# A change to a kernel

A Trainium2 kernel in raw Bass. Each change is traced through the code before it is run; then its result is given, and at the end why.

## The inputs

From the reference program:

~~~python
kernel_name = 'mk_seq_preln_d1_jaxref_r8_9dc5e4'
~~~

The reference program's inputs, by name, type and shape:

~~~text
L0_attn_x: float32 [4, 1024, 128]
L0_attn_Wq: float32 [1024, 128]
L0_attn_Wk: float32 [1024, 128]
L0_attn_Wv: float32 [1024, 128]
L0_attn_Wo: float32 [128, 1024]
L0_attn_bo: float32 [128]
L0_ffn_w_gate: float32 [352, 128]
L0_ffn_w_up: float32 [352, 128]
L0_ffn_w_down: float32 [128, 352]
~~~

## The kernel

This version passes the check below. Parts that the changes do not touch are left out, as marked.

~~~python
import math
from contextlib import ExitStack
import concourse.bass as bass
from concourse import mybir
F32 = mybir.dt.float32
F32R = mybir.dt.float32r
BF16 = mybir.dt.bfloat16
F16 = mybir.dt.float16
U32 = mybir.dt.uint32
ALU = mybir.AluOpType
ACT = mybir.ActivationFunctionType
AX = mybir.AxisListType
P = 128
B, N, DIM = 4, 1024, 128
HEADS, DH = 16, 64
FF = 352
PAIRS = HEADS // 2
NPAIR = B * PAIRS
TILES = B * N // P
TB = N // P
HALF = N // 2
JT = N // P
IT = HALF // P
SLOTS = JT
QB = 16
FFC = [(0, 128), (128, 128), (256, 96)]
SCALE = float(DH) ** -0.5
LN_EPS = 1e-5
SM_EPS = 1e-10
LIFT = 64.0
# ... lines 31 to 50 stand in the diff
AT_H_BEGIN, AT_H = ((3, 6),), ((0, 0), (0, 4), (1, 0), (1, 4), (1, 6))
AT_LN_STATS, AT_LN_MEAN, AT_LN = ((1, 0), (1, 4)), (1, 6), ((1, 2), (1, 4), (2, 0), (2, 2))
AT_W = ((1, 0), (1, 0), (1, 4), (1, 6), (1, 6), (1, 6))
AT_W2 = ((2, 2), (2, 2), (2, 4), (2, 6), (2, 6), (2, 6))
W_QUANT = ((5, AT_W), (7, AT_W2), (8, AT_W))
AT_W_LIFT = {AT_W: (1, 5), AT_W2: (2, 5)}
AT_X_LIFT, AT_H_LIFT = (3, 5), (0, 5)
# ... lines 58 to 63 stand in the diff
        return
    eng.wait_ge(sem, n)
def flags(r):
    return 2 <= r <= NPAIR + 1, 1 <= r <= NPAIR, r < NPAIR
def ffn_two(r, stage):
    at = r - FIRST_FFN - stage
    return at // 2 if at >= 0 and at % 2 == 0 and at // 2 < TWOS else None
def runs(r, n):
    prev, cur, nxt = flags(r)
    name = JOBS[n][0][0]
    if name in "qkv":
        return nxt
    if name in "to":
        return prev
    if name in "xgu":
        return ffn_two(r, 1) is not None
    if name in "hd":
        return ffn_two(r, 2) is not None
    if name == "n":
        return 2 <= r <= 2 * (B - 1) and r % 2 == 0
    if name == "w":
        return r == W_QUANT[int(JOBS[n][0][1])][0]
    return cur if JOBS[n][ON_PE][0] < 3 else nxt
def job_before(r, n):
    for back in range(2):
        if r - back < 0:
            return None
        for m in reversed(range(n if back == 0 else len(JOBS))):
            if JOBS[m][1] == JOBS[n][1] and runs(r - back, m):
                return m, back
    return None
def job_ready(g, r, n):
# ... lines 96 to 101 stand in the diff
    with ExitStack() as ctx:
        def sb(name, shape, dt=F32):
            return ctx.enter_context(nc.sbuf_tensor(name, shape, dt))
        def psum(name, shape):
            return ctx.enter_context(nc.psum_tensor(name, shape, F32))
        def sem(name):
            return ctx.enter_context(nc.semaphore(name))
        ident = sb("ident", [P, P])
        x2 = sb("x2", [P, B, TB, DIM])
        xT = [sb(f"xT_{part}", [P, B, N], F16) for part in ("high", "low")]
        xn = sb("xn", [P, TB, DIM])
        bo_b = sb("bo_b", [P, DIM])
        eps = sb("ln_eps", [P, TB])
        half = sb("minus_half", [P, TB])
# ... lines 116 to 121 left out
        q_hl = [sb(f"q_hl{n}", [P, N], F16) for n in range(4)]
        q_hm = [sb(f"q_hm{n}", [P, N], F16) for n in range(4)]
        k_hh = [sb(f"k_hh{n}", [P, N], F16) for n in range(4)]
        k_l1 = [sb(f"k_l1{n}", [P, N], F16) for n in range(4)]
        q_parts = [sb(f"q_{part}", [P, N], F16) for part in ("high", "low")]
        k_parts = [sb(f"k_{part}", [P, N], F16) for part in ("high", "low")]
# ... lines 128 to 133 left out
        k_inv = sb("k_inv", [P, PAIRS])
        k_scale = sb("k_scale", [P, PAIRS])
        lift = sb("lift", [P, 1])
# ... lines 137 to 160 stand in the diff
        s_hf = sem("ln_consts_made")
        s_wl = [sem(f"{w}_loaded") for w in ("wq", "wk", "wv", "wo")]
        s_vs = sem("w_scale_step")
        s_kh = sem("wk_half_scaled")
        s_ws = [sem(f"{w}_scaled") for w in ("wq", "wk", "wv", "wo")]
        s_ks = sem("head_scale_step")
# ... lines 167 to 169 left out
        s_we = sem("wT_low_made")
# ... lines 171 to 177 left out
        s_xt = sem("xn_turned")
# ... lines 179 to 181 left out
        s_lo = sem("lo_made")
# ... lines 183 to 187 left out
        s_ob = sem("o_taken")
        s_v = sem("v_made")
        s_lp = sem("p_low_made")
        s_st = sem("scores_t_ready")
        s_ex = sem("exp_done")
        s_sm = sem("scores_ready")
        s_mx = sem("max_taken")
        s_mh = sem("max_row_high_made")
        s_mr = sem("max_row_low_made")
# ... lines 197 to 216 stand in the diff
            if name[0] in "qk":
                return s_lo, 4 * g + (0 if name[0] == "k" else 2) + c + 1
            if name[0] == "v":
                return s_v, 2 * g + c + 1
            if name[0] == "t":
                return s_ot, 2 * (g - 2) + c + 1
            if name[0] == "o":
                return s_x2, 2 * (g - 2) + c + 1
            if name[0] == "n":
                return s_xe, 2 * (g // 2) + c + 1
            if name[0] == "w":
                return ffn.s_we, c + 1
            if name[0] in "xd":
                return ffn.taken[name[0]], ffn_two(g, 1 if name == "x" else 2) + 1
            if name[0] in ffn.taken:
                return ffn.taken[name[0]], 2 * ffn_two(g, 2 if name[0] == "h" else 1) + c + 1
            return s_mr, 4 * (g - 1) + unit + 2
# ... lines 234 to 242 left out
        def _(sp):
# ... lines 244 to 251 left out
            def round_(g, r, q):
                prev, cur, nxt = flags(r)
                def place_max(k):
                    head, half = (k + 1) // 2 % 2, (k + 1) % 2
                    n, u = 2 * (q if k < 3 else 1 - q) + head, (k + 1) % 2
                    wait(sp, s_mr, 4 * (g - 1) + k + 2)
                    for part, rows in enumerate((m_high, m_low)):
                        sp.dma_start(q_hm[n][part:part + 1, half * HALF:(half + 1) * HALF]
                                     .rearrange("a (t i) -> a t i", t=IT), rows[u][:, :]).then_inc(s_md[u], 16)
# ... lines 261 to 264 left out
                if nxt:
                    n = 2 * (1 - q)
                    wait(sp, s_hi, 4 * g + 2)
                    for h in range(2):
                        high = k_parts[0][h * DH:(h + 1) * DH, :]
                        sp.dma_start(k_hh[n + h][0:DH, :], high).then_inc(s_dkh[h], 16)
                        sp.dma_start(k_hh[n + h][DH:P, :], high).then_inc(s_dkh[h], 16)
                    wait(sp, s_lo, 4 * g + 2)
                    for h in range(2):
                        sp.dma_start(k_l1[n + h][DH:P, :], k_parts[1][h * DH:(h + 1) * DH, :]).then_inc(s_dkl[h], 16)
                if cur:
                    place_max(1)
                if nxt:
                    wait(sp, s_hi, 4 * g + 4)
                    for h in range(2):
                        high = q_parts[0][h * DH:(h + 1) * DH, :]
                        sp.dma_start(q_hl[n + h][0:DH, :], high).then_inc(s_dqh[h], 16)
                        if r:
                            sp.dma_start(q_hm[n + h][DH:P, :], high).then_inc(s_dqh[h], 16)
                    wait(sp, s_lo, 4 * g + 4)
                    for h in range(2):
                        sp.dma_start(q_hl[n + h][DH:P, :], q_parts[1][h * DH:(h + 1) * DH, :]).then_inc(s_dql[h], 16)
# ... lines 287 to 295 left out
        def _(pool):
            pool.memset(half[:, :], -0.5).then_inc(s_hf, 1)
# ... lines 298 to 303 left out
            for n in range(4):
                pool.memset(k_l1[n][0:DH, :].bitcast(F32), 0.0).then_inc(s_kz, 1)
            for n in range(4):
                pool.memset(q_hm[n][0:DH, :].bitcast(F32), 0.0).then_inc(s_qz, 1)
            ffn.constants(pool)
            pool.wait_ge(s_hf, 3)
            def root(b):
                pool.wait_ge(s_dl, 3 * b + 3)
                pool.tensor_tensor(var_eps[:, :], mv[:, :, 1], eps[:, :], ALU.add).then_inc(s_rs, 1)
                pool.wait_ge(s_rs, 4 * b + 1)
                pool.tensor_tensor(rstd[:, :], var_eps[:, :], half[:, :], ALU.pow).then_inc(s_rs, 1)
# ... lines 315 to 317 left out
            def bias(b):
                pool.wait_ge(s_xn, 4 * (b + 1))
                pool.tensor_tensor(x2[:, b, :, :], x2[:, b, :, :],
                                   bo_b[:, :].unsqueeze(1).to_broadcast([P, TB, DIM]), ALU.add).then_inc(s_bo, 1)
# ... lines 322 to 337 left out
            bias(0)
            def round_(g, r, q):
                prev, cur, nxt = flags(r)
                for k in range(4):
                    for s in range(SLOTS):
# ... lines 343 to 352 stand in the diff
                            root((r + 1) // 2)
                        if 3 <= r < 2 * B and r % 2 and (k, s) == (3, SLOTS - 1):
                            bias(r // 2)
# ... lines 356 to 367 stand in the diff
        def _(pe):
            pe.wait_ge(s_id, 2)
            def turn_x(bank, b, c):
                pe.wait_ge(s_xn, 4 * b + 2 * c + 2)
                for t in range(4):
                    last = pe.transpose(bank[:, t * P:(t + 1) * P], xn[:, 4 * c + t, :], ident[:, :])
                return last
            def turn_w(m, h, bank):
                for a in range(4):
                    last = pe.transpose(bank[:, a * P:(a + 1) * P], w_raw[:, m, 4 * h + a, :], ident[:, :])
# ... lines 378 to 400 stand in the diff
                return x[:, bass.ds(g // PAIRS, 1), at:at + n].rearrange("p a n -> p (a n)")
            def job(name, g, r, q, n):
# ... lines 403 to 410 stand in the diff
                if name[0] in "qk":
                    for w, a in ((0, 0), (0, 1), (1, 0)):
                        last = pe.matmul(bank[:, :], of_pair(wT[w], "qk".index(name[0]), g), of_batch(xT[a], g, c * HALF, HALF),
                                         start=(w == 0 and a == 0), stop=(w == 1))
                elif name[0] == "v":
# ... lines 416 to 419 left out
                elif name[0] == "t":
                    wait(pe, s_on, 8 * (g - 1) - 2 * (1 - c))
                    for t in range(4):
                        last = pe.transpose(bank[:, t * P:(t + 1) * P], o_n[1 - q][:, 4 * c + t, :], ident[:, :])
# ... lines 424 to 431 left out
                elif name[0] == "w":
                    last = ffn.turn_weights(pe, bank, c, ident)
                elif name[0] in "xguhd":
                    last = ffn.job(pe, name[0], c, bank, ffn_two(r, 2 if name[0] in "hd" else 1), ident)
                else:
                    unit = JOBS[n][ON_PE][0]
                    wait(pe, s_mx, 4 * (4 * (g - 1) + unit + 2))
                    last = pe.transpose(bank[0:IT, 0:P], negm[(unit + 1) % 2][:, :], ident[:, :])
                last.then_inc(mb_ready[JOBS[n][1]], 1)
            def round_(g, r, q):
                prev, cur, nxt = flags(r)
                if r == 1:
# ... lines 444 to 478 stand in the diff
                                wait(pe, s_md[k % 2], 32 * (2 * (g - 1) + k // 2 + 1))
                                if half == 0:
                                    wait(pe, s_dkl[head], 16 * g)
                                    wait(pe, s_dql[head], 16 * g)
                            wait(pe, s_ex, 32 * (g - 1) + slot - 1)
                            pe.matmul(st[s % 2][:, :], k_hh[n][:, s * P:(s + 1) * P],
                                      q_hl[n][:, half * HALF:(half + 1) * HALF], start=True, stop=False)
                            pe.matmul(st[s % 2][:, :], k_l1[n][:, s * P:(s + 1) * P],
                                      q_hm[n][:, half * HALF:(half + 1) * HALF], start=False, stop=True
# ... lines 488 to 519 stand in the diff
                if r == W_QUANT[2][0]:
                    pe.wait_ge(ffn.s_we, 3)
            rounds(pe, round_)
            ffn.tensor(pe, ident)
        @block.scalar
        def _(act):
            def high_x(b, c, bank):
                nc.scalar.activation(xT[0][:, b, c * HALF:(c + 1) * HALF], bank[:, :], ACT.Copy).then_inc(s_xh, 1)
            def high_w(n):
                m, h = W_TURNS[n]
                act.wait_ge(s_wt, n + 1)
                nc.scalar.activation(wT[0][:, m, 4 * h:4 * h + 4, :].rearrange("p a n -> p (a n)"), w_banks[n][:, :],
                                     ACT.Copy).then_inc(s_wh, 1)
            act.wait_ge(s_vs, 5)
            for a in range(PAIRS):
# ... lines 535 to 544 stand in the diff
                cols = slice(c * HALF, (c + 1) * HALF)
                ready = job_ready(g, r, m)
                if name[0] == "q":
                    wait(act, mb_ready[JOBS[m][1]], ready)
                    for h in range(2 * (1 - c)):
                        wait(act, s_dqh[h], 32 * g)
                    nc.scalar.activation(q_parts[0][:, cols], bank[:, :], ACT.Copy).then_inc(s_hi, 1)
                elif name[0] == "k":
                    if g == 0:
                        act.wait_ge(s_ks, 8)
                    wait(act, mb_ready[JOBS[m][1]], ready)
                    for h in range(2 * (1 - c)):
                        wait(act, s_dkh[h], 32 * g)
                    nc.scalar.activation(k_parts[0][:, cols], bank[:, :], ACT.Copy,
                                         scale=k_scale[:, g % PAIRS:g % PAIRS + 1]).then_inc(s_hi, 1)
                elif name[0] == "t":
                    wait(act, mb_ready[JOBS[m][1]], ready)
                    nc.scalar.activation(oT[:, cols], bank[:, :], ACT.Copy).then_inc(s_ot, 1)
                elif name[0] == "v":
                    wait(act, mb_ready[JOBS[m][1]], ready)
                    nc.scalar.activation(v[1 - q][:, 4 * c:4 * c + 4, :, 2:2 + DH],
                                         bank[:, :].rearrange("p (t h d) -> p t h d", t=4, h=2), ACT.Copy).then_inc(s_vh, 1)
                elif name[0] == "n":
                    wait(act, mb_ready[JOBS[m][1]], ready)
                    high_x(r // 2, c, bank)
                elif name[0] == "w":
                    wait(act, mb_ready[JOBS[m][1]], ready)
                    ffn.take_weights(bank, c)
                elif name[0] in "xgh":
                    wait(act, mb_ready[JOBS[m][1]], ready)
                    ffn.take_scalar(name[0], c, bank)
                elif name[0] == "m":
                    wait(act, mb_ready[JOBS[m][1]], ready)
                    nc.scalar.activation(m_high[(JOBS[m][ON_PE][0] + 1) % 2][:, :], bank[0:IT, 0:P],
                                         ACT.Copy, scale=1.0 / MAX_UNIT).then_inc(s_mh, 1)
            def normed(b, c):
                act.wait_ge(s_rs, 4 * b + 4)
                if c == 0:
                    wait(act, s_xe, 2 * b)
                for t in range(2 * c, 2 * c + 2):
# ... lines 585 to 604 stand in the diff
                        if ffn_two(r, 0) is not None and (k, s) == AT_NORM:
# ... lines 606 to 636 stand in the diff
        def _(dve):
            def ln_stats(b, c):
                if c == 0:
# ... lines 640 to 657 left out
            def low_x(b, c, bank):
                high = xT[0][:, b, c * HALF:(c + 1) * HALF]
                dve.wait_ge(s_xh, 2 * b + c + 1)
                nc.vector.tensor_tensor(xT[1][:, b, c * HALF:(c + 1) * HALF], bank[:, :], high, ALU.subtract
                                        ).then_inc(s_xe, 1)
# ... lines 663 to 673 left out
            def scales(a, b, at):
# ... lines 675 to 680 left out
                nc.vector.reciprocal(w_inv[:, a:b, :], w_scale[:, a:b, :]).then_inc(s_vs, 1)
# ... lines 682 to 684 left out
            nc.vector.tensor_tensor(qk_scale[:, :], w_scale[:, 0, :], w_scale[:, 1, :], ALU.mult).then_inc(s_ks, 1)
            for c in range(4):
                ln(0, c)
            def head_tops():
                dve.wait_ge(s_kt, 1)
                nc.vector.tensor_reduce(head_top[:, :], sm_banks[0][0:PAIRS, 0:P].rearrange("a (h d) -> a h d", h=2),
                                        AX.X, ALU.max).then_inc(s_ks, 1)
                dve.wait_ge(s_ks, 2)
                nc.vector.tensor_scalar(head_top[:, :], head_top[:, :], TINY, None, ALU.max).then_inc(s_ks, 1)
                dve.wait_ge(s_ks, 3)
                nc.vector.tensor_tensor(head_diag[:, :, :], ident[0:PAIRS, 0:PAIRS].unsqueeze(1).to_broadcast([PAIRS, 2, PAIRS]),
                                        head_top[:, :].unsqueeze(2).to_broadcast([PAIRS, 2, PAIRS]), ALU.mult).then_inc(s_ks, 1)
            def head_scales():
                dve.wait_ge(s_kt, 2)
                tops = sm_banks[0][:, P:P + 2 * PAIRS].rearrange("p (h a) -> p h a", h=2)
                nc.vector.tensor_scalar(exp_scale[:, :, :], tops, SCALE, None, ALU.mult).then_inc(s_ks, 1)
                for h in range(2):
                    rows = slice(h * DH, (h + 1) * DH)
                    nc.vector.reciprocal(k_inv[rows, :], tops[rows, h, :]).then_inc(s_ks, 1)
                dve.wait_ge(s_ks, 7)
                nc.vector.tensor_tensor(k_scale[:, :], qk_scale[:, :], k_inv[:, :], ALU.mult).then_inc(s_ks, 1)
            def low_w(n):
                m, h = W_TURNS[n]
                dve.wait_ge(s_wh, n + 1)
                nc.vector.tensor_tensor(wT[1][:, m, 4 * h:4 * h + 4, :].rearrange("p a n -> p (a n)"), w_banks[n][:, :],
                                        wT[0][:, m, 4 * h:4 * h + 4, :].rearrange("p a n -> p (a n)"), ALU.subtract
# ... lines 711 to 720 stand in the diff
            def take(name, g, r, q, m):
                bank, c = mb[JOBS[m][1]], int(name[1:] or 0)
                cols = slice(c * HALF, (c + 1) * HALF)
                if name[0] == "q":
# ... lines 725 to 727 left out
                    nc.vector.tensor_tensor(q_parts[1][:, cols], bank[:, :], q_parts[0][:, cols], ALU.subtract
                                            ).then_inc(s_lo, 1)
                elif name[0] == "k":
# ... lines 731 to 733 left out
                    nc.vector.scalar_tensor_tensor(out=k_parts[1][:, cols], in0=bank[:, :],
                                                   scalar=k_scale[:, g % PAIRS:g % PAIRS + 1], in1=k_parts[0][:, cols],
                                                   op0=ALU.mult, op1=ALU.subtract).then_inc(s_lo, 1)
# ... lines 737 to 741 left out
                elif name[0] == "v":
                    part = v[1 - q][:, 4 * c:4 * c + 4, :, :]
                    wait(dve, s_vh, 2 * g + c + 1)
                    nc.vector.tensor_tensor(part[:, :, :, 2 + DH:2 + 2 * DH], bank[:, :].rearrange("p (t h d) -> p t h d", t=4, h=2),
                                            part[:, :, :, 2:2 + DH], ALU.subtract).then_inc(s_v, 1)
                elif name[0] == "n":
                    low_x(r // 2, c, bank)
                elif name[0] in "gud":
                    wait(dve, mb_ready[JOBS[m][1]], job_ready(g, r, m))
                    ffn.take_vector(dve, name[0], c, bank, x2, ffn_two(r, 2 if name == "d" else 1))
                elif name[0] == "o":
                    dst = x2[:, bass.ds((g - 2) // PAIRS, 1), 4 * c:4 * c + 4, :].rearrange("p a t d -> p (a t d)")
                    wait(dve, mb_ready[JOBS[m][1]], job_ready(g, r, m))
                    if r <= 2 or r == FIRST_FFN:
# ... lines 756 to 783 stand in the diff
                            if (k, s) in AT_LN_STATS:
                                ln_stats((r + 1) // 2, AT_LN_STATS.index((k, s)))
                            if (k, s) == AT_LN_MEAN:
                                ln_mean((r + 1) // 2)
                        for n, (at, places) in enumerate(W_QUANT):
                            for part, place in enumerate(places):
                                if r == at and (k, s) == place:
                                    ffn.quant_weights(dve, n, part)
                        ffn.beside_vector(dve, x2, r, (k, s))
                        if r == NPAIR + 1:
                            if (k, s) == (1, 5):
                                dve.wait_ge(s_x2, 2 * NPAIR - 1)
                                ffn.late_stats(dve, x2, 0)
# ... lines 797 to 803 stand in the diff
            rounds(dve, round_)
            ffn.vector(dve, x2)
ALL_BUT_LAST = -1
class Ffn:
    STEPS = 10
    LATE = (TILES - EARLY) // 2
    def __init__(self, nc, sb, sem, st, sm, ob, mb, probs, p_low, xn, ln_small, ln_consts):
        self.nc = nc
        self.gate, self.up, self.turn, self.down = st, sm, ob, mb
# ... lines 813 to 816 left out
        self.eps, self.half, self.minus = ln_consts
# ... lines 818 to 827 left out
        flat, at = xn[:, :, :].rearrange("p t d -> p (t d)"), FF
# ... lines 829 to 845 left out
        self.xn = flat[:, 0:N].rearrange("p (t d) -> p t d", t=TB)
# ... lines 847 to 852 left out
        self.s_we = sem("wT_made")
# ... lines 854 to 862 left out
        self.taken = {"x": self.s_xqT, "g": self.s_ha, "u": self.s_hm, "h": self.s_hT, "d": self.s_fin}
        self.s_xt = sem("late_x_turned")
# ... lines 865 to 871 left out
        self.s_dn = sem("late_down_ready")
# ... lines 873 to 883 left out
    def quant(self, dve, scratch, data, width, at, part=None):
        nc, q = self.nc, self.s_q
        nb = width // QB
        amax, scale, inv = (a[:, 0:nb] for a in scratch[0:3])
# ... lines 888 to 892 left out
        if part in (ALL_BUT_LAST, 0):
            nc.vector.tensor_reduce(amax, blocks(data), AX.X, ALU.max, apply_absolute_value=True).then_inc(q, 1)
            dve.wait_ge(q, at + 1)
            nc.vector.tensor_scalar(scale, amax, 1.0 / 6.0, 1e-12, ALU.mult, ALU.max).then_inc(q, 1)
        if part in (ALL_BUT_LAST, 1):
            dve.wait_ge(q, at + 2)
            nc.vector.tensor_scalar(inv, scale, 1.0 + 2.0 ** -23, None, ALU.mult).then_inc(q, 1)
            dve.wait_ge(q, at + 3)
            nc.vector.reciprocal(inv, inv).then_inc(q, 1)
# ... lines 902 to 906 left out
        if part == ALL_BUT_LAST:
# ... lines 908 to 910 left out
            nc.vector.tensor_tensor(v, v, w, ALU.add).then_inc(q, 1)
            dve.wait_ge(q, at + 8)
            nc.vector.tensor_tensor(v, w, v, ALU.subtract).then_inc(q, 1)
        if part == 3:
            dve.wait_ge(q, at + 7)
            nc.vector.scalar_tensor_tensor(out=v, in0=w, scalar=MAGIC_HALF, in1=v, op0=ALU.max, op1=ALU.add).then_inc(q, 1)
# ... lines 917 to 920 left out
        if part == 5:
            dve.wait_ge(q, at + 9)
            nc.vector.tensor_tensor(blocks(data), blocks(v), spread(scale), ALU.mult).then_inc(q, 1)
    def lift_steps(self, act, width, at):
        w = self.small[4][:, 0:width]
        act.wait_ge(self.s_q, at + 6)
        self.nc.scalar.activation(w, w, ACT.Copy, scale=MAGIC_HALF).then_inc(self.s_q, 1)
    def beside_scalar(self, act, r, here):
        for n, (at, places) in enumerate(W_QUANT):
# ... lines 930 to 946 left out
        for c, (at, m) in enumerate(FFC):
# ... lines 948 to 952 left out
    def take_weights(self, bank, n):
# ... lines 954 to 959 left out
        last.then_inc(self.s_we, 1)
# ... lines 961 to 998 left out
    def root(self, pool, n):
        pool.wait_ge(self.s_st, 2 * n + 2)
        pool.tensor_tensor(self.ve1[:, :], self.mv1[:, :, 1], self.eps[:, 0:2], ALU.add).then_inc(self.s_rt, 1)
        pool.wait_ge(self.s_rt, 4 * n + 1)
        pool.tensor_tensor(self.rs1[:, :], self.ve1[:, :], self.half[:, 0:2], ALU.pow).then_inc(self.s_rt, 1)
# ... lines 1004 to 1006 left out
    def normed(self, act, x2, n):
        x = self.two(x2, n)
        act.wait_ge(self.s_rt, 4 * n + 4)
        for t in range(2):
            last = self.nc.scalar.activation(self.xq[:, t * DIM:(t + 1) * DIM], x[:, t, :], ACT.Identity,
                                             bias=self.nm1[:, t:t + 1], scale=self.rs1[:, t:t + 1])
# ... lines 1013 to 1035 left out
    def take_scalar(self, name, t, bank):
        nc = self.nc
        if name == "x":
            nc.scalar.activation(self.xqT1[:, :], bank[:, 0:2 * P], ACT.Copy).then_inc(self.s_xqT, 1)
        elif name == "g":
            nc.scalar.activation(self.th[:, :], bank[:, 0:FF], ACT.Tanh, scale=0.5).then_inc(self.s_th, 1)
        else:
            m = FFC[2][1]
            nc.scalar.activation(self.hT1[:, t, 0:2, :].rearrange("p c n -> p (c n)"), bank[:, 0:2 * P], ACT.Copy)
            nc.scalar.activation(self.hT1[0:m, t, 2, :], bank[0:m, 2 * P:3 * P], ACT.Copy).then_inc(self.s_hT, 1)
    def take_vector(self, dve, name, t, bank, x2, n):
        nc = self.nc
        if name == "g":
            dve.wait_ge(self.s_th, 2 * n + t + 1)
            nc.vector.scalar_tensor_tensor(out=self.ha[:, :], in0=self.th[:, :], scalar=1.0, in1=bank[:, 0:FF],
                                           op0=ALU.add, op1=ALU.mult).then_inc(self.s_ha, 1)
# ... lines 1052 to 1055 left out
        else:
            x = self.two(x2, n).rearrange("p t d -> p (t d)")
            nc.vector.tensor_tensor(x, x, bank[:, 0:2 * DIM], ALU.add).then_inc(self.s_fin, 1)
# ... lines 1059 to 1080 left out
    def gpsimd(self, pool):
        def root(c):
# ... lines 1083 to 1085 left out
            pool.tensor_tensor(self.ve8[:, tiles], self.mv8[:, tiles, 1], self.eps[:, tiles], ALU.add).then_inc(self.s_rt, 1)
            pool.wait_ge(self.s_rt, n + 1)
            pool.tensor_tensor(self.rs8[:, tiles], self.ve8[:, tiles], self.half[:, tiles], ALU.pow).then_inc(self.s_rt, 1)
# ... lines 1089 to 1102 left out
    def tensor(self, pe, ident):
        def turn_x(c):
            pe.wait_ge(self.s_lq, c + 1)
            for t in range(4):
                last = pe.transpose(self.turn[c][:, t * P:(t + 1) * P], self.xn[:, 4 * c + t, :], ident[:, :])
            last.then_inc(self.s_xt, 1)
# ... lines 1109 to 1115 left out
        def down(i):
# ... lines 1117 to 1121 left out
            for t in range(2):
# ... lines 1123 to 1127 left out
                last.then_inc(self.s_dn, 1)
# ... lines 1129 to 1136 left out
    def scalar(self, act):
        nc = self.nc
        def copy_x(c):
            act.wait_ge(self.s_xt, c + 1)
# ... lines 1141 to 1180 left out
    def vector(self, dve, x2):
        nc = self.nc
        def add(i):
# ... lines 1184 to 1223 left out
~~~

## The check

Each version is built for the chip and then run in the instruction-level simulator with its race detector on. The run must end, and the outputs must be finite and agree with the reference within bounds. A version can fail by a data race, a semaphore race, a deadlock, NaN or inf, wrong values, a read of memory that it has not written, or a refusal by the build. The simulator fills memory that was never written with NaN and refuses most reads of bytes that still belong to an earlier tile.

## Change 1, to the kernel above

~~~diff
--- before.py
+++ after.py
@@ -31,20 +31,21 @@
 MAX_UNIT = 1024.0
 TINY = 2.0 ** -126
 EPS_LIFTED = SM_EPS * math.exp(SCALE * LIFT)
-VC = 1 + 2 * DH
-VL = 1 + DH
-OT = 256
+VC = 1 + DH
 MAGIC_HALF = 1.5 * 2.0 ** 22
 EXPONENT = 0x7F800000
-JOBS = [("k0", 0, (0, 1), (0, 2), (0, 2)), ("m", 1, (0, 1), (0, 2), (0, 2)), ("k1", 1, (0, 3), (0, 4), (0, 4)),
-        ("q0", 0, (0, 5), (0, 6), (0, 6)), ("t0", 0, (0, 7), (1, 0), None), ("m", 0, (1, 1), (1, 2), (1, 2)),
-        ("q1", 1, (1, 1), (1, 2), (1, 2)), ("o0", 0, (1, 3), None, (1, 4)), ("x", 0, (1, 5), (1, 6), None),
-        ("t1", 1, (1, 5), (1, 6), None), ("g0", 0, (1, 7), (2, 0), (2, 2)), ("h0", 0, (1, 7), (2, 0), None),
-        ("w2", 0, (1, 7), (2, 0), None), ("o1", 1, (1, 7), None, (2, 0)), ("m", 1, (2, 1), (2, 2), (2, 2)),
-        ("u0", 1, (2, 3), None, (2, 4)), ("h1", 1, (2, 3), (2, 4), None), ("w0", 1, (2, 3), (2, 4), None),
-        ("v0", 0, (2, 3), (2, 4), (2, 4)), ("g1", 0, (2, 7), (3, 0), (3, 2)), ("d", 0, (2, 7), None, (3, 0)),
-        ("n0", 0, (2, 7), (3, 0), (3, 0)), ("w1", 0, (2, 7), (3, 0), None), ("v1", 1, (2, 7), (3, 0), (3, 0)),
-        ("u1", 1, (3, 1), None, (3, 2)), ("m", 1, (3, 3), (3, 4), (3, 4)), ("n1", 0, (3, 3), (3, 4), (3, 4))]
+MB, X0, X1 = range(3)
+JOBS = [("m", X1, (0, 1), (0, 2), (0, 2)), ("k0", X0, (0, 1), (0, 2), (0, 2)), ("k1", MB, (0, 2), (0, 3), (0, 3)),
+        ("q0", X0, (0, 5), (0, 6), (0, 6)), ("t0", X1, (0, 6), (0, 7), None),
+        ("m", X1, (1, 1), (1, 2), (1, 2)), ("o0", X0, (1, 1), None, (1, 2)), ("q1", MB, (1, 2), (1, 3), (1, 3)),
+        ("t1", X0, (1, 5), (1, 6), None), ("x", MB, (1, 5), (1, 6), None),
+        ("g0", MB, (1, 7), (2, 0), (2, 2)), ("h0", MB, (1, 7), (2, 0), None), ("w2", MB, (1, 7), (2, 0), None),
+        ("m", X1, (2, 1), (2, 2), (2, 2)), ("o1", X0, (2, 1), None, (2, 2)),
+        ("h1", MB, (2, 3), (2, 4), None), ("w0", MB, (2, 3), (2, 4), None),
+        ("u0", X1, (2, 5), None, (2, 6)), ("n0", X0, (2, 5), (2, 6), (2, 6)),
+        ("g1", MB, (2, 7), (3, 0), (3, 2)), ("d", MB, (2, 6), None, (2, 7)), ("w1", MB, (2, 7), (3, 0), None),
+        ("m", X1, (3, 1), (3, 2), (3, 2)), ("u1", X0, (3, 1), None, (3, 2)), ("v0", MB, (3, 3), (3, 4), (3, 4)),
+        ("v1", X0, (3, 5), (3, 6), (3, 6)), ("n1", X1, (3, 5), (3, 6), (3, 6))]
 ON_PE, ON_ACT, ON_DVE = 2, 3, 4
 AT_ROOT, AT_STATS, AT_NORM = (2, 0), (2, 0), (2, 3)
 AT_X, AT_X_END = ((2, 6), (3, 2), (3, 4), (3, 6)), ((0, 0), (1, 0))
@@ -58,6 +59,7 @@
 FIRST_FFN = PAIRS + 1
 EARLY = (B - 1) * TB
 TWOS = EARLY // 2
+VALUES = {1: ((0, 0),), 2: ((0, 1),), 3: ((0, 2),), 4: ((1, 0),), 5: ((0, 3),), 6: ((1, 1),), 7: ((1, 2), (1, 3))}
 W_TURNS = ((1, 0), (0, 0), (2, 0), (2, 1), (1, 1), (0, 1))
 def wait(eng, sem, n):
     if isinstance(n, int) and n <= 0:
@@ -96,6 +98,24 @@
     def of(r, last=len(JOBS)):
         return sum(1 for m in range(last) if JOBS[m][1] == JOBS[n][1] and runs(r, m))
     return sum(of(a) for a in range(r)) + of(r) * (g - r) + of(r, n + 1)
+def has_max(r, k):
+    prev, cur, nxt = flags(r)
+    return cur if k < 2 else nxt
+def job_ahead(r, k, s, bank):
+    for back in range(2):
+        places = [(JOBS[m][ON_PE], m) for m in range(len(JOBS)) if r >= back and JOBS[m][1] == bank and runs(r - back, m)
+                  and (back or JOBS[m][ON_PE] < (k, s))]
+        if places:
+            place, m = max(places)
+            return m, back, (r - back, *place)
+    return None
+def maxima_ahead(r, k, s):
+    for back in range(r + 1):
+        for a in reversed(range(8)):
+            at = (a // 2, 4 * (a % 2))
+            if (back or at <= (k, s)) and has_max(r - back, at[0]):
+                return 4 * (4 * (r - back - 1) + at[0] + 2) + 2 * (a % 2), (r - back, *at)
+    return None
 def jobs_at(engine, r, k, s):
     return [n for n, job in enumerate(JOBS) if job[engine] == (k, s) and runs(r, n)]
 def build(nc, x, wq, wk, wv, wo, bo, w_gate, w_up, w_down, out):
@@ -137,24 +157,24 @@
         w_inv = sb("w_inv", [P, 3, PAIRS])
         wT = [sb(f"wT_{part}", [P, 3, PAIRS, P], F16) for part in ("high", "low")]
         wo_s = sb("wo_s", [P, PAIRS, DIM])
-        v = [sb(f"v{n}", [P, JT, 2, VC + 1], F16) for n in range(2)]
+        v = [sb(f"v{n}", [P, JT, 2, 2 + 2 * DH], F16) for n in range(2)]
         probs = [sb(f"probs{n}", [P, JT, HALF]) for n in range(2)]
         p_low = [sb(f"p_low{n}", [P, JT, HALF], F16) for n in range(2)]
         w_raw = probs[0][:, 0:6, :].rearrange("p a (b d) -> p (a b) d", d=DIM).rearrange("p (m a) d -> p m a d", m=3)
         negm = [sb(f"negm{n}", [P, IT]) for n in range(2)]
         m_high = [sb(f"m_high{n}", [IT, P], F16) for n in range(2)]
         m_low = [sb(f"m_low{n}", [IT, P], F16) for n in range(2)]
-        den = sb("den", [P, 2, 2])
-        rden = sb("rden", [P, 2, 2])
-        oscl = [sb(f"oscl{n}", [P, 2, 2 * DH]) for n in range(2)]
+        den = sb("den", [P, 2, IT])
+        rden = sb("rden", [P, 2, IT])
+        o_raw = [sb(f"o_raw{n}", [P, IT, VC]) for n in range(2)]
         o_n = [sb(f"o_n{n}", [P, TB, 2 * DH]) for n in range(2)]
         oT = sb("oT", [P, N])
         st_pair = psum("st", [P, 2, HALF])
         st = [st_pair[:, n, :] for n in range(2)]
-        sm = psum("sm", [P, 2, 512])
-        sm_banks = [sm[:, n, :] for n in range(2)]
-        ob = [psum(f"ob{n}", [P, 512]) for n in range(2)]
-        mb = [psum(f"mb{n}", [P, 512]) for n in range(2)]
+        sm = psum("sm", [P, 4, 512])
+        sm_banks = [sm[:, n, :] for n in range(4)]
+        ob = psum("ob", [P, 512])
+        mb = [psum("mb", [P, 512]), sm_banks[2], sm_banks[3]]
         s_x = [sem(f"x_loaded{b}") for b in range(B)]
         s_c = sem("consts_loaded")
         s_id = sem("ident_made")
@@ -197,20 +217,19 @@
         s_md = [sem(f"max_rows_placed{n}") for n in range(2)]
         s_pv = sem("pv_done")
         s_on = sem("o_normalised")
-        s_dn = sem("sums_taken")
+        s_dn = sem("sums_made")
         s_nr = sem("norm_step")
         s_ot = sem("oT_made")
         s_x2 = sem("x2_added")
         s_bo = sem("bias_added")
-        mb_ready = [sem(f"mb_ready{n}") for n in range(2)]
+        mb_ready = [sem(f"mb_ready{n}") for n in range(3)]
         s_out = sem("out_written")
-        w_banks = [st[0], st[1], sm_banks[0], sm_banks[1], ob[0], ob[1]]
-        ffn = Ffn(nc, sb, sem, st, sm_banks, ob, mb, probs, p_low, xn,
+        w_banks = [st[0], st[1], st[0], st[1], ob, mb[MB]]
+        ffn = Ffn(nc, sb, sem, st, sm_banks[0:2], sm_banks[2:4], [ob, mb[MB]], probs, p_low, xn,
                   (stats, mv, var_eps, rstd), (eps, half, minus))
-        def output_of(g, q, k, bank):
-            back = 1 if bank == 0 else 2
-            pq, pk = (q, k - back) if k >= back else (1 - q, k + 4 - back)
-            return 2 * (4 * (g - 1) + k - back) + bank, pq, pk // 2, (pk % 2) * IT + 2 * bank
+        def output_of(g, q, k):
+            pq, pk = (q, k - 2) if k >= 2 else (1 - q, k + 2)
+            return 4 * (g - 1) + k - 2, pq, pk // 2, (pk % 2) * IT
         def taken(m, g):
             name, unit = JOBS[m][0], JOBS[m][ON_PE][0]
             c = int(name[1:] or 0)
@@ -343,10 +362,6 @@
                         if cur:
                             wait(pool, s_ex, 32 * (g - 1) + 8 * k + s + 1)
                             low_part(k % 2, s).then_inc(s_lp, 1)
-                        if s == 2 and (prev if k < 2 else cur):
-                            join(g, q, k, 1)
-                        if s == 6 and (prev if k < 1 else cur):
-                            join(g, q, k, 0)
                         if ffn_two(r, 0) is not None and (k, s) == AT_ROOT:
                             ffn.root(pool, ffn_two(r, 0))
                         if 1 <= r < 2 * B - 1 and r % 2 and (k, s) == AT_ROOT:
@@ -356,12 +371,6 @@
             def low_part(b, j):
                 p = probs[b][:, j, :]
                 return pool.tensor_tensor(p_low[b][:, j, :], p, p.bitcast(BF16)[:, 1::2], ALU.subtract)
-            def join(g, q, k, bank):
-                at, pq, head, t = output_of(g, q, k, bank)
-                o = oscl[bank][:, :, :]
-                wait(pool, s_ob, at + 1)
-                pool.tensor_tensor(o_n[pq][:, t:t + 2, head * DH:(head + 1) * DH], o[:, :, 0:DH],
-                                   o[:, :, DH:2 * DH], ALU.add).then_inc(s_on, 1)
             rounds(pool, round_)
             ffn.gpsimd(pool)
         @block.tensor
@@ -378,23 +387,24 @@
                 last.then_inc(s_wt, 1)
             pe.wait_ge(s_ks, 1)
             pe.transpose(sm_banks[0][0:PAIRS, 0:P], qk_scale[:, :], ident[:, :]).then_inc(s_kt, 1)
-            turn_x(mb[0], 0, 0).then_inc(s_xt, 1)
+            turn_x(mb[X0], 0, 0).then_inc(s_xt, 1)
             pe.wait_ge(s_kh, 1)
             turn_w(1, 0, st[0])
-            turn_x(mb[1], 0, 1).then_inc(s_xt, 1)
+            turn_x(mb[MB], 0, 1).then_inc(s_xt, 1)
             pe.wait_ge(s_ks, 4)
             pe.matmul(sm_banks[0][:, P:P + 2 * PAIRS], ones_8[:, :], head_diag[:, :, :].rearrange("c h a -> c (h a)"),
                       start=True, stop=True).then_inc(s_kt, 1)
             pe.wait_ge(s_ws[0], 1)
             turn_w(0, 0, st[1])
             def turn_rest():
-                pe.wait_ge(s_ks, 8)
+                pe.wait_ge(s_we, 2)
                 pe.wait_ge(s_ws[2], 1)
-                turn_w(2, 0, sm_banks[0])
-                turn_w(2, 1, sm_banks[1])
+                turn_w(2, 0, st[0])
+                turn_w(2, 1, st[1])
                 pe.wait_ge(s_ws[1], 1)
-                turn_w(1, 1, ob[0])
-                turn_w(0, 1, ob[1])
+                turn_w(1, 1, ob)
+                wait(pe, s_lo, 4)
+                turn_w(0, 1, mb[MB])
             def of_pair(w, m, g):
                 return w[:, m, bass.ds(g % PAIRS, 1), :].rearrange("p a n -> p (a n)")
             def of_batch(x, g, at, n):
@@ -403,8 +413,13 @@
                 bank = mb[JOBS[n][1]]
                 c = int(name[1:] or 0)
                 before = job_before(r, n)
-                if before is not None:
+                maxima = maxima_ahead(r, *JOBS[n][ON_PE]) if JOBS[n][1] != MB else None
+                if maxima is not None and (before is None or maxima[1] > (r - before[1], *JOBS[before[0]][ON_PE])):
+                    wait(pe, s_mx, maxima[0] + 1)
+                elif before is not None:
                     wait(pe, *taken(before[0], g - before[1]))
+                if r == 0 and name == "v0":
+                    pe.wait_ge(s_we, 6)
                 if r == 0 and name[0] in "kq":
                     pe.wait_ge(s_xe, c + 1)
                     pe.wait_ge(s_we, 1 + "kq".index(name[0]))
@@ -444,35 +459,33 @@
                     pe.wait_ge(s_init, 4)
                     pe.wait_ge(s_k1, 4)
                     pe.wait_ge(s_ws[3], 1)
-                    pe.wait_ge(s_mx, 8)
                 for k in range(4):
                     head, half = k // 2, k % 2
                     unit = 4 * (g - 1) + k
-                    def scores(s):
+                    def scores(d):
                         n = 2 * q + 1 if k < 2 else 2 * (1 - q)
                         h = n % 2
-                        if k % 2 == 0 and s == 1:
+                        if k % 2 == 0 and d == 0:
                             wait(pe, s_dkh[h], 32 * (g + (1 if k else 0)))
                             wait(pe, s_dqh[h], 32 * (g + (1 if k else 0)))
-                        pair = 4 * (unit + 2) + s // 2
-                        if r == 0:
+                        earlier = maxima_ahead(r, k, 4 * d - 1)
+                        for bank in (X0, X1):
+                            last = job_ahead(r, k, 4 * d, bank)
+                            if last is not None and (earlier is None or last[2] >= earlier[1]):
+                                wait(pe, *taken(last[0], g - last[1]))
+                        for a in range(2):
+                            pair = 4 * (unit + 2) + 2 * d + a
                             wait(pe, s_mx, pair - 1)
-                        else:
-                            wait(pe, s_mx, pair)
-                        if r == 0 and pair == 1:
-                            pe.wait_ge(s_we, 6)
-                        banks = st_pair if r == 0 and pair % 2 == 0 else sm
-                        t = half * IT + s // 2
-                        for h, q_rows in enumerate((q_hl[n], q_hm[n])):
-                            rows = slice(h * DH, (h + 1) * DH)
-                            last = pe.matmul(banks[:, h, :], q_rows[rows, t * P:(t + 1) * P],
-                                             k_hh[n][rows, h * 512:(h + 1) * 512], start=True, stop=True)
-                        last.then_inc(s_sm, 2)
+                            t = half * IT + 2 * d + a
+                            for h, q_rows in enumerate((q_hl[n], q_hm[n])):
+                                rows = slice(h * DH, (h + 1) * DH)
+                                last = pe.matmul(sm_banks[2 * (1 - a) + h], q_rows[rows, t * P:(t + 1) * P],
+                                                 k_hh[n][rows, h * 512:(h + 1) * 512], start=True, stop=True)
+                            last.then_inc(s_sm, 2)
                     for s in range(SLOTS):
                         slot = 8 * k + s
-                        has_max = cur if k < 2 else nxt
-                        if has_max and s % 2:
-                            scores(s)
+                        if has_max(r, k) and s % 4 == 0:
+                            scores(s // 4)
                         if cur:
                             n = 2 * q + head
                             if s == 0:
@@ -488,32 +501,32 @@
                                       ).then_inc(s_st, 1)
                         if prev if k == 0 else cur:
                             pq, ph = (1 - q, 1) if k == 0 else (q, (k - 1) // 2)
-                            bank, low, t = s // 4, s // 2 % 2, 2 * (s // 4) + s % 2
-                            if s % 4 == 0:
-                                wait(pe, s_ob, 2 * (unit - 1) + bank - 1)
-                            if k == 1 and s == 0:
-                                wait(pe, s_v, 2 * g)
-                            for j in range(JT):
-                                if s == 0 and j == 0:
-                                    wait(pe, s_ex, 8 * unit - 1)
-                                if s == 0 and j == JT - 1:
+                            for low, t in VALUES.get(s, ()):
+                                if (low, t) == (0, 0):
+                                    wait(pe, s_ob, unit - 1)
                                     wait(pe, s_ex, 8 * unit)
-                                if s == 2 and j == 0:
+                                    if k == 1:
+                                        wait(pe, s_v, 2 * g)
+                                if (low, t) == (1, 0):
                                     wait(pe, s_lp, JT * unit)
-                                if low:
-                                    p = p_low[1 - k % 2][:, j, t * P:(t + 1) * P]
-                                else:
+                                o = t * VC
+                                for j in range(JT):
+                                    v_j = v[pq][:, j, ph, :]
+                                    if low:
+                                        last = pe.matmul(ob[:, o:o + VC], p_low[1 - k % 2][:, j, t * P:(t + 1) * P],
+                                                         v_j[:, 1:1 + VC], start=False, stop=(j == JT - 1),
+                                                         skip_group_check=True)
+                                        continue
                                     p = probs[1 - k % 2][:, j, :].bitcast(BF16)[:, 2 * t * P + 1:2 * (t + 1) * P:2]
-                                o = (t % 2) * OT
-                                n = VL if low else VC
-                                last = pe.matmul(ob[bank][:, o:o + n], p, v[pq][:, j, ph, 1:1 + n],
-                                                 start=(j == 0 and s % 4 == 0), stop=(j == JT - 1 and low == 1),
-                                                 skip_group_check=True)
-                            if s % 4 == 3:
+                                    pe.matmul(ob[:, o:o + VC], p, v_j[:, 1:1 + VC], start=(t == 0 and j == 0), stop=False,
+                                              skip_group_check=True)
+                                    pe.matmul(ob[:, o + 1:o + VC], p, v_j[:, 1 + VC:1 + VC + DH], start=False, stop=False,
+                                              skip_group_check=True)
+                            if s == SLOTS - 1:
                                 last.then_inc(s_pv, 1)
                         for n in jobs_at(ON_PE, r, k, s):
                             job(JOBS[n][0], g, r, q, n)
-                        if r == 0 and (k, s) == (1, 1):
+                        if r == 0 and (k, s) == (3, 2):
                             turn_rest()
                 if r == 2 * (B - 1):
                     pe.wait_ge(s_xe, 2 * B)
@@ -535,10 +548,10 @@
                 last = nc.scalar.activation(w_raw[:, 0, a, :], w_raw[:, 0, a, :], ACT.Copy, scale=w_inv[:, 0, a:a + 1])
             last.then_inc(s_ws[0], 1)
             act.wait_ge(s_xt, 1)
-            high_x(0, 0, mb[0])
+            high_x(0, 0, mb[X0])
             high_w(0)
             act.wait_ge(s_xt, 2)
-            high_x(0, 1, mb[1])
+            high_x(0, 1, mb[MB])
             high_w(1)
             def take(name, g, r, q, m):
                 bank, c = mb[JOBS[m][1]], int(name[1:] or 0)
@@ -585,20 +598,18 @@
                     last = nc.scalar.activation(xn[:, t, :], x2[:, b, t, :], ACT.Identity, bias=nmr[:, t:t + 1],
                                                 scale=rstd[:, t:t + 1])
                 last.then_inc(s_xn, 1)
-            def sums(g, q, k, bank):
-                at = output_of(g, q, k, bank)[0]
+            def out_taken(g, q, k):
+                at = output_of(g, q, k)[0]
                 wait(act, s_pv, at + 1)
-                nc.scalar.activation(den[:, bank, :], ob[bank][:, 0:OT + 1:OT], ACT.Copy, bias=EPS_LIFTED
-                                     ).then_inc(s_dn, 1)
+                nc.scalar.activation(o_raw[k % 2][:, :, :].rearrange("p t n -> p (t n)"), ob[:, 0:IT * VC], ACT.Copy
+                                     ).then_inc(s_ob, 1)
             def round_(g, r, q):
                 prev, cur, nxt = flags(r)
                 for k in range(4):
                     unit = 4 * (g - 1) + k
                     for s in range(SLOTS):
-                        if s == 1 and (prev if k < 2 else cur):
-                            sums(g, q, k, 1)
-                        if s == 5 and (prev if k < 1 else cur):
-                            sums(g, q, k, 0)
+                        if s == 0 and (prev if k < 2 else cur):
+                            out_taken(g, q, k)
                         if 2 <= r <= 2 * (B - 1) and r % 2 == 0 and (k, s) in AT_LN:
                             normed(r // 2, AT_LN.index((k, s)))
                         ffn.beside_scalar(act, r, (k, s))
@@ -606,31 +617,29 @@
                             ffn.normed(act, x2, ffn_two(r, 0))
                         for n in jobs_at(ON_ACT, r, k, s):
                             take(JOBS[n][0], g, r, q, n)
-                        if r == 0 and (k, s) == (1, 2):
+                        if r == 0 and (k, s) == (1, 3):
                             wait(act, s_hi, 4)
                             for h in range(2):
                                 act.dma_start(q_hm[h][DH:P, :], q_parts[0][h * DH:(h + 1) * DH, :]).then_inc(s_dqh[h], 16)
+                        if r == 0 and (k, s) == (3, 3):
                             for n in range(2, 6):
                                 high_w(n)
                         if cur:
                             wait(act, s_st, 32 * (g - 1) + 8 * k + s + 1)
                             if s == 0:
-                                wait(act, s_pv, 2 * (unit - 1))
+                                wait(act, s_pv, unit - 1)
                             pair, head = (g - 1) % PAIRS, k // 2
                             nc.scalar.activation(probs[k % 2][:, s, :], st[s % 2][:, :], ACT.Exp, bias=lift[:, 0:1],
                                                  scale=exp_scale[:, head, pair:pair + 1]).then_inc(s_ex, 1)
-                        if s == 2 and (prev if k < 2 else cur):
-                            scaled(g, q, k, 1)
-                        if s == 6 and (prev if k < 1 else cur):
-                            scaled(g, q, k, 0)
-            def scaled(g, q, k, bank):
-                at = output_of(g, q, k, bank)[0]
+                        if s in (3, 4) and (prev if k < 2 else cur):
+                            scaled(g, q, k, 2 * (s - 3))
+            def scaled(g, q, k, first):
+                at, pq, head, tile = output_of(g, q, k)
                 wait(act, s_nr, at + 1)
-                wait(act, s_on, at - 1)
-                for t in range(2):
-                    last = nc.scalar.activation(oscl[bank][:, t, :], ob[bank][:, t * OT + 1:t * OT + VC], ACT.Copy,
-                                                scale=rden[:, bank, t:t + 1])
-                last.then_inc(s_ob, 1)
+                for t in range(first, first + 2):
+                    last = nc.scalar.activation(o_n[pq][:, tile + t, head * DH:(head + 1) * DH], o_raw[k % 2][:, t, 1:VC],
+                                                ACT.Copy, scale=rden[:, k % 2, t:t + 1])
+                last.then_inc(s_on, 1)
             rounds(act, round_)
             ffn.scalar(act)
         @block.vector
@@ -711,10 +720,10 @@
                                         ).then_inc(s_we, 1)
             dve.wait_ge(s_id, 2)
             head_tops()
-            low_x(0, 0, mb[0])
+            low_x(0, 0, mb[X0])
             low_w(0)
             head_scales()
-            low_x(0, 1, mb[1])
+            low_x(0, 1, mb[MB])
             low_w(1)
             top(2)
             scales(2, 3, 6)
@@ -756,28 +765,28 @@
                         dve.wait_ge(s_bo, 1 if r <= 2 else B)
                     wait(dve, s_x2, 2 * (g - 2) + c)
                     nc.vector.tensor_tensor(dst, dst, bank[:, :], ALU.add).then_inc(s_x2, 1)
-            def reciprocals(g, q, k, bank):
-                at = output_of(g, q, k, bank)[0]
+            def reciprocals(g, q, k):
+                at = output_of(g, q, k)[0]
+                wait(dve, s_ob, at + 1)
+                nc.vector.tensor_scalar(den[:, k % 2, :], o_raw[k % 2][:, :, 0], EPS_LIFTED, None, ALU.add).then_inc(s_dn, 1)
                 wait(dve, s_dn, at + 1)
-                nc.vector.reciprocal(rden[:, bank, :], den[:, bank, :]).then_inc(s_nr, 1)
+                nc.vector.reciprocal(rden[:, k % 2, :], den[:, k % 2, :]).then_inc(s_nr, 1)
             def round_(g, r, q):
                 prev, cur, nxt = flags(r)
                 for k in range(4):
                     unit = 4 * (g - 1) + k
                     for s in range(SLOTS):
-                        has_max = cur if k < 2 else nxt
-                        if has_max and s % 2:
-                            wait(dve, s_sm, 8 * (unit + 2) + s + 1)
-                            banks = st_pair if r == 0 and s // 2 % 2 == 0 else sm
-                            nc.vector.tensor_reduce(negm[k % 2][:, s // 2:s // 2 + 1], banks[:, :, :].rearrange("p a n -> p (a n)"),
+                        if has_max(r, k) and s % 4 < 2:
+                            pair = 4 * (unit + 2) + 2 * (s // 4) + s % 4
+                            wait(dve, s_sm, 2 * (pair + 1))
+                            banks = sm[:, 2 * (1 - s % 4):2 * (1 - s % 4) + 2, :]
+                            nc.vector.tensor_reduce(negm[k % 2][:, pair % 4:pair % 4 + 1], banks.rearrange("p a n -> p (a n)"),
                                                     AX.X, ALU.max, negate=True).then_inc(s_mx, 1)
-                        if s == 1 and (prev if k < 2 else cur):
-                            reciprocals(g, q, k, 1)
-                        if s == 5 and (prev if k < 1 else cur):
-                            reciprocals(g, q, k, 0)
+                        if s == 0 and (prev if k < 2 else cur):
+                            reciprocals(g, q, k)
                         for n in jobs_at(ON_DVE, r, k, s):
                             take(JOBS[n][0], g, r, q, n)
-                        if r == 0 and (k, s) == (1, 2):
+                        if r == 0 and (k, s) == (3, 3):
                             for n in range(2, 6):
                                 low_w(n)
                         if 1 <= r < 2 * B - 1 and r % 2:
@@ -797,7 +806,7 @@
                             if (k, s) == (2, 1):
                                 dve.wait_ge(s_x2, 2 * NPAIR)
                                 ffn.late_stats(dve, x2, 1)
-                                dve.wait_ge(s_pv, 8 * NPAIR)
+                                dve.wait_ge(s_pv, 4 * NPAIR)
                                 ffn.late_x(dve, x2, 0)
                             if (k, s) == (3, 1):
                                 ffn.late_x(dve, x2, 1)
~~~

### Trace

1. The diff, hunk by hunk.
   - Constants and `JOBS`: `VC` becomes 65, `VL` and `OT` go, three job banks `MB, X0, X1` appear, and every job gets new PE, ACT and DVE slots.
   - `VALUES`, `has_max`, `job_ahead`, `maxima_ahead`: new schedule helpers.
   - Buffers: `den`, `rden`, `o_raw` replace `oscl`. PSUM becomes `st` 2, `sm` 4, `ob` 1, `mb` 1.
   - `mb_ready` has three semaphores, `w_banks` is remapped, and `output_of` loses its bank.
   - Pool: `join` goes.
   - PE: `turn_rest` moves to round 0 (3,2). Scores are issued two pairs at a time, values go into one `ob` bank.
   - ACT: `out_taken` and a new `scaled`; `high_w` moves to (3,3).
   - DVE: new `reciprocals`, maxima at `s % 4 < 2`, `low_w` at (3,3), and `s_pv` target `4 * NPAIR`.

2. PSUM space: 2+4+1+1 = 8 banks, which is exactly the bank count. `ob` uses 4*65 = 260 fp32 columns of 512, so each output is inside one bank.

3. Does accumulation in `ob` survive the interleaving? Only t=0, j=0 has `start`. The Trainium skill's PSUM page says this clears the bank's written bits, and a later matmul without it overwrites where the bit is clear. Tile t=1 starts at column 65 and overwrites. The second matmul on columns `o + 1` then adds. The low products run after their t in every `VALUES` entry: (1,0) at s=4, (1,3) last at s=7. `v_j[:, 1+VC:1+VC+DH]` is 66:130, the low half that DVE writes at `2 + DH`. Sums are sound.

4. Reuse of `ob`: at `unit`, PE waits `s_ob >= unit - 1`. `out_taken` at that unit handles output unit-2 and raises `s_ob` to unit-1, after `s_pv >= unit - 1`. For unit 5: output 3, `s_pv` 4, `s_ob` 4. PE raised `s_pv` to 4 at s=7 of unit 4. Ordered, without a cycle. ACT rewrites `probs[k % 2]` after `s_pv >= unit - 1`, which covers values of unit-2.

5. The `o_raw` path: ACT writes, `s_ob`; DVE forms `den`, `s_dn`, then `rden`, `s_nr`; ACT waits `s_nr >= at + 1`, then increments `s_on` twice. Eight per round results. `t0` waits 8*(g-1)-2 = through pk=2, whose halves finish at ACT (0,4), before PE (0,6). `t1` waits 8*(g-1), reached at ACT (1,4). Closed.

6. Scores against jobs in X0 and X1. Pair a=0 uses banks 2 and 3, a=1 uses 0 and 1; DVE picks the same. PE waits `s_mx >= pair - 1`, covering pair-2. For r=1, k=1, pair 12: job `m` at (1,1) on X1 gets `maxima_ahead` value 4*(0+1+2) = 12 and waits 13, so pair 12 is reduced. The scores at (1,4) find `m` as the last X1 job and wait `s_mr` 3, given at DVE (1,2). Is the use of `r` where others use `g` stale? `taken` calls `ffn_two(g, ...)`, which compares and tests `g` as a Python number, which points to unrolled rounds; `rounds` itself is left out.

7. List order against PE order: `g1` at (2,7) stands before `d` at (2,6) on MB. `g` runs for r = 10, 12, ... and `d` for r = 11, 13, ..., so they never share a round. X0 and X1 are in ascending order.

8. Round 0 setup. `turn_rest` waits `s_we` 2 before st[0] and st[1], and `s_lo` 4 before `mb[MB]`. ACT and DVE take the four at (3,3), and `v0` at PE (3,3) waits `s_we` 6. With `s_ks` 8 removed, is `sm_banks[0]` protected from pair 1? `k1` waits `s_xe` 2, from `low_x(0, 1)`, which DVE issues after `head_scales`. VectorE's queue is strict FIFO per the Trainium skill. Closed.

9. Moved jobs against fixed slots on DVE. In round `NPAIR + 1` = 33, unchanged lines read `if (k, s) == (1, 5): dve.wait_ge(s_x2, 2 * NPAIR - 1)` and `if (k, s) == (2, 1): dve.wait_ge(s_x2, 2 * NPAIR)`. Who supplies these counts? The `"o"` branch of DVE's own `take` ends in `.then_inc(s_x2, 1)`, twice per round with `prev`, that is r = 2 to 33. That makes 32*2 = 64 increments in all, and `taken` gives the same count: 2*(g-2)+c+1.
   - `o0`: DVE slot (1,2), g=33, raises `s_x2` to 63. The wait for 63 at (1,5) passes.
   - `o1`: the old table had DVE slot (2,0), before (2,1). The new entry is `("o1", X0, (2,1), None, (2,2))`, so its DVE add comes at (2,2).
   - At (2,1) `s_x2` is 63 and DVE waits for 64. The 64th increment belongs to the DVE instruction issued one slot later.

10. Could another engine bring it to 64? No printed line outside that branch increments `s_x2`, and the numbering `2 * (g - 2) + c` before each add leaves no room for an extra. The `jobs_at` loop precedes the block within a slot, but (2,1) lists no `o1` for DVE. The wait stands in front of its only producer in DVE's in-order stream, on every schedule.

11. Remaining moves: `d` at PE (2,6) follows `h1` taken at ACT (2,4). `u0` at DVE (2,6) precedes `g1` at (3,2), which rewrites `ha`. The last `s_pv` is 4*32 = 128 after k=0 of round 33, matching `4 * NPAIR`. None adds a fault.

12. Forecast: PSUM sharing, accumulation and round 0 hold as far as printed. The certain fault is in the last pair round: DVE stops at (2,1) on `s_x2` 64, which only its own `o1` add at (2,2) can give. PE, ACT and the final stage then starve, so the expected first failure is a hang.

Verdict before the run: it deadlocks (chance of passing: 3 in 100).

### Result

The version deadlocked.

~~~text
DeadlockException: Deadlock detected!
simulate(): machine quiescent with 65 timeline(s) still parked — deadlock:
  core 0 I-24296: parked on SemWait { wait: SyncWait { sync_type: semaphore, id: 187, ant_name: Some("late_quantised"), wait_mode: sem_ge_imm, wait_value: Some(1), wait_reg: None }, receive_overhead_ns: 29 }
  core 0 I-28813: parked on SemWait { wait: SyncWait { sync_type: semaphore, id: 178, ant_name: Some("late_x_turned"), wait_mode: sem_ge_imm, wait_value: Some(1), wait_reg: None }, receive_overhead_ns: 8 }
~~~

## Trying a fix

Step 9 found it. PE's wait for `late_quantised` 1 and ACT's for `late_x_turned` 1 starve behind DVE's `s_x2` wait for 64. The late block has to follow `o1`; moving it to (2, 2) keeps the new job table, and `jobs_at` runs first there.

~~~diff
--- before.py
+++ after.py
@@ -804,5 +804,5 @@
                                 dve.wait_ge(s_x2, 2 * NPAIR - 1)
                                 ffn.late_stats(dve, x2, 0)
-                            if (k, s) == (2, 1):
+                            if (k, s) == (2, 2):
                                 dve.wait_ge(s_x2, 2 * NPAIR)
                                 ffn.late_stats(dve, x2, 1)
~~~

At (2, 2) DVE issues the `o1` add before the wait, so the 64th increment precedes it. `late_stats` and `late_x` keep their order, and the second `late_x` still follows at (3, 1). The wait on `s_pv` for 128 is met by PE in slot group 0 of that round. No count or buffer changes. The remaining risk is a race or wrong value in left-out lines that the hang hid, perhaps in the final stage's remapped banks. Chance of passing: 88 in 100.

The patched version passed the check.

The run confirms that the hang is gone and that no second fault shows in the simulator; the patched version was not run on a chip. The patch cures the fault by placing the late block one slot later in DVE's program, after the `o1` add. Taking `o1` on DVE at (2, 1) is another place, untested. That PE waits for `late_quantised` rests on left-out lines: the name of `s_lq` is not printed.

## Why change 1 failed

A wait that precedes its sole producer in one engine's program can never be met; that comes from the code. Before the change the table took `o1` on DVE at (2, 0), one slot ahead of the wait, and nothing else held the two in that order. The Trainium skill's PSUM page calls the VectorE queue strict FIFO, so a chip would hang as well; not run.

The trace in hindsight. The forecast was right, and steps 9 and 10 decided it.

Step 1 is false in two details, neither of which touches the forecast. Not "every job gets new PE, ACT and DVE slots": `k0`, `q0`, `x`, `t1`, `g0`, `h0`, `w2`, `h1`, `w0`, `g1`, `w1`, `u1` and the first three `m` entries keep their slots. And `den` and `rden` are reshaped, not new; only `o_raw` takes the place of `oscl`. On whether `r` can stand for `g`, step 6 rested on a guess about the left-out `rounds`: "points to unrolled rounds". The printed `of(r) * (g - r)` allows g to differ from r, so that stays open. Step 8 leaned on queue order, while `dve.wait_ge(s_ks, 7)` in `head_scales` already covers the reads of `sm_banks[0]`.

The patched version keeps the new PSUM sharing, the `ob` accumulation and the round 0 order, so those doubts are settled for the simulator only.

To carry over. When a job table moves an engine's work to a later slot, check every wait that keeps its old place. Increments that only the waiting engine can supply must be issued before the wait. Where another engine supplies them, check that it can reach them without work that stands behind the wait. The last round needs its own count, because no later round adds increments.
